# A change to a kernel

A Trainium2 kernel in Tile for eight cores. Each change is traced through the code before it is run; then its result is given, and at the end why.

## The inputs

From the reference program:

~~~python
kernel_name = 'mk_sandwich_d1_jaxref_r2_dba93c'
_drawn_inputs = setup_float32
def setup_float32(seed: int=0):
    np.random.seed(seed)
    _w = jnp.asarray
    def _L0_attn_setup():
        import math
        import jax, jax.numpy as jnp
        import numpy as np
        B, S, D, H = (2, 1024, 512, 16)
        HD = D // H
        key = jax.random.key(0)
        k1, k2, k3 = jax.random.split(key, 3)
        h = jax.random.normal(k1, (B, S, D), dtype=jnp.float32)
        Wqvk = jax.random.normal(k2, (D, 3 * D), dtype=jnp.float32) * (1.0 / math.sqrt(D))
        Wo = jax.random.normal(k3, (D, D), dtype=jnp.float32) * (1.0 / math.sqrt(D))
        return {'h': h, 'Wqvk': Wqvk, 'Wo': Wo}
    _L0_attn_in = _L0_attn_setup()
    def _L0_ffn_setup():
        import jax, jax.numpy as jnp
        import numpy as np
        B, S, D_MODEL, D_FF = (4, 1024, 512, 2048)
        def _quantum_transform(hidden, theta, w_real, w_imag):
            imag = w_imag * jnp.sin(theta + hidden * 0.1)
            quantum_phase = jnp.cos(theta) * w_real + jnp.sin(theta) * w_imag
            return hidden + quantum_phase * imag * 0.1
        key = jax.random.key(0)
        ks = jax.random.split(key, 8)
        return {'x': jax.random.normal(ks[0], (B, S, D_MODEL), dtype=jnp.float32), 'W1': jax.random.normal(ks[1], (D_MODEL, D_FF), dtype=jnp.float32) * (1.0 / np.sqrt(D_MODEL)), 'b1': jnp.zeros((D_FF,), dtype=jnp.float32), 'quantum_phases': jax.random.normal(ks[2], (D_FF,), dtype=jnp.float32) * (2.0 * np.pi), 'quantum_weights_real': jax.random.normal(ks[3], (D_FF,), dtype=jnp.float32) * 0.1, 'quantum_weights_imag': jax.random.normal(ks[4], (D_FF,), dtype=jnp.float32) * 0.1, 'W2': jax.random.normal(ks[5], (D_FF, D_MODEL), dtype=jnp.float32) * (1.0 / np.sqrt(D_FF)), 'b2': jnp.zeros((D_MODEL,), dtype=jnp.float32)}
    _L0_ffn_in = _L0_ffn_setup()
    _d = {'L0_attn_h': _L0_attn_in['h'], 'L0_attn_Wqvk': _L0_attn_in['Wqvk'], 'L0_attn_Wo': _L0_attn_in['Wo'], 'L0_ffn_W1': _L0_ffn_in['W1'], 'L0_ffn_b1': _L0_ffn_in['b1'], 'L0_ffn_quantum_phases': _L0_ffn_in['quantum_phases'], 'L0_ffn_quantum_weights_real': _L0_ffn_in['quantum_weights_real'], 'L0_ffn_quantum_weights_imag': _L0_ffn_in['quantum_weights_imag'], 'L0_ffn_W2': _L0_ffn_in['W2'], 'L0_ffn_b2': _L0_ffn_in['b2']}
    _x0 = _d['L0_attn_h']
    _d['L0_attn_h'] = jax.random.normal(jax.random.fold_in(jax.random.key(0), 1), (8, 1024, 512), dtype=_x0.dtype)
    del _x0
    return _d
def setup_float32(seed=0):
    import zlib
    import numpy as np
    out = dict(_drawn_inputs(seed))
    spreads = {'L0_ffn_b1': (0.0, 0.1), 'L0_ffn_b2': (0.0, 0.1)}
    factors = {'L0_ffn_quantum_phases': 8.0,
     'L0_ffn_quantum_weights_real': 39.4,
     'L0_ffn_quantum_weights_imag': 8.0}
    for name, (base, spread) in spreads.items():
        noise = np.random.default_rng([zlib.crc32(name.encode()), seed]).standard_normal(out[name].shape)
        drawn = base * np.exp(spread * noise) if base else spread * noise
        out[name] = jnp.asarray(drawn.astype(out[name].dtype))
    for name, factor in factors.items():
        out[name] = (out[name] * factor).astype(out[name].dtype)
    return out
def setup_inputs():
    return {k: jnp.asarray(v).astype(jnp.bfloat16) for k, v in setup_float32(0).items()}
~~~

## The kernel

This version passes the check below.

~~~python
import math
import concourse.bass as bass
import concourse.tile as tile
from concourse import mybir
from concourse.kernels.custom_comms.operand import get_peer_info
from concourse.libnrt import PhysicalAddress, logical_to_physical_core_id
BF = mybir.dt.bfloat16
F32 = mybir.dt.float32
F16 = mybir.dt.float16
ACT = mybir.ActivationFunctionType
ALU = mybir.AluOpType
S, D, H, HD, FF = 1024, 512, 16, 32, 2048
NT = S // 128
NK = D // 128
NF = FF // 128
EPS = 1e-5
SCALE = 1.0 / math.sqrt(D)
TWO_PI = 6.283185
I32, I16 = mybir.dt.int32, mybir.dt.int16
TURN = 65536.0
LIMIT = 60.0
NORM_DELAY = 8000
def input_shard_spec():
    return {"L0_attn_h": (("core_a", "core_b", "hbm"), None, None)}
def kernel(tc, ins, outs):
    nc = tc.nc
    out = outs[0]
    x_d = ins["L0_attn_h"]
    with (
        tc.sbuf_pool(name="const", bufs=1) as cp,
        tc.sbuf_pool(name="act", bufs=1) as ap,
        tc.sbuf_pool(name="work", bufs=2) as wp,
        tc.sbuf_pool(name="small", bufs=6) as sp,
        tc.psum_pool(name="ps", bufs=1) as pp,
    ):
        E = mybir.EngineType
        x = ap.tile([128, NT, D], BF, name="x")
        xv = x_d[0].rearrange("(t p) d -> p t d", p=128)
        wq, wv, wk = (cp.tile([128, NK, D], BF, name=n) for n in ("wq", "wv", "wk"))
        wqv = ins["L0_attn_Wqvk"].rearrange("(k p) n -> p k n", p=128)
        wo = cp.tile([128, NK, D], BF, name="wo")
        w1 = cp.tile([128, NK, FF], BF, name="w1")
        w2 = cp.tile([128, NF, D], BF, name="w2")
        vecs = cp.tile([64, 128], BF, name="vecs")
        b2 = cp.tile([128, D], BF, name="b2")
        for t in range(4):
            (nc.sync, nc.scalar)[t % 2].dma_start(out=x[:, t, :], in_=xv[:, t, :])
        nc.sync.dma_start(out=wv[:], in_=wqv[:, :, D : 2 * D])
        nc.scalar.dma_start(out=wk[:], in_=wqv[:, :, 2 * D :])
        nc.sync.dma_start(out=wq[:], in_=wqv[:, :, 0:D])
        nc.sync.dma_start(out=x[:, 4:8, :], in_=xv[:, 4:8, :])
        for i, n in enumerate(
            ("L0_ffn_quantum_phases", "L0_ffn_quantum_weights_real", "L0_ffn_quantum_weights_imag", "L0_ffn_b1")
        ):
            nc.sync.dma_start(out=vecs[16 * i : 16 * i + 16, :], in_=ins[n].rearrange("(t p) -> t p", p=128))
        nc.sync.dma_start(out=wo[:], in_=ins["L0_attn_Wo"].rearrange("(k p) n -> p k n", p=128))
        nc.sync.dma_start(out=w1[:], in_=ins["L0_ffn_W1"].rearrange("(k p) n -> p k n", p=128))
        nc.sync.dma_start(out=w2[:], in_=ins["L0_ffn_W2"].rearrange("(k p) n -> p k n", p=128))
        nc.sync.dma_start(out=b2[:], in_=ins["L0_ffn_b2"][:].partition_broadcast(128))
        ident = cp.tile([128, 128], BF, name="ident")
        nc.vector.memset(ident[:], 1.0)
        nc.gpsimd.affine_select(
            out=ident[:], in_=ident[:], pattern=[[-1, 128]], compare_op=ALU.is_equal, fill=0.0, base=0, channel_multiplier=1
        )
        epst = cp.tile([128, 1], F32, name="epst")
        nc.vector.memset(epst[:], EPS)
        mhalf = cp.tile([128, 1], F32, name="mhalf")
        nc.vector.memset(mhalf[:], -0.5)
        v = ap.tile([128, NT, H, HD + 1], BF, name="v")
        nc.gpsimd.memset(v[:, :, :, HD : HD + 1], 1.0)
        x1 = mine = ap.tile([128, NT, D], BF, name="x1")
        o = ap.tile([128, NT, D], BF, name="o")
        warm = o[:, 0, :]
        nc.vector.memset(warm, 1.0)
        def mm_tile(dt=F32):
            t = pp.tile([128, 512], dt, name="mm", tag="mm", bufs=2)
            return t
        def low_half(i32):
            return i32.bitcast(I16).rearrange("p (n two) -> p n two", two=2)[:, :, 0]
        vt = cp.tile([128, 64], F32, name="vt")
        turns = cp.tile([128, 2, 16], F32, name="turns")
        amp = cp.tile([128, 16], F32, name="amp")
        ph, wr, wi, b1 = (vt[:, 16 * i : 16 * i + 16] for i in range(4))
        def consts():
            vt_ps = mm_tile(BF)
            nc.tensor.transpose(vt_ps[:, :64], vecs[:], ident[:64, :64])
            nc.vector.tensor_copy(vt[:], vt_ps[:, :64])
            for c in range(2):
                nc.vector.tensor_scalar(turns[:, c, :], ph, TURN / (2 * math.pi), c * TURN / 4, ALU.mult, ALU.add)
        def amplitudes():
            sc_i = cp.tile([128, 2, 16], I32, name="sc_i")
            nc.vector.tensor_copy(sc_i[:], turns[:])
            sc = cp.tile([128, 2, 16], F32, name="sc")
            sin = nc.scalar.activation(
                sc[:],
                low_half(sc_i[:].rearrange("p a b -> p (a b)")).rearrange("p (a b) -> p a b", a=2),
                ACT.Sin,
                scale=TWO_PI / TURN,
            )
            chain("sin", sin)
            tmp = cp.tile([128, 16], F32, name="tmp")
            nc.vector.tensor_mul(amp[:], sc[:, 1, :], wr)
            nc.vector.tensor_mul(tmp[:], sc[:, 0, :], wi)
            nc.vector.tensor_add(amp[:], amp[:], tmp[:])
            nc.vector.tensor_mul(amp[:], amp[:], wi)
            nc.vector.tensor_scalar(amp[:], amp[:], 0.1, None, ALU.mult)
        fill = []
        clock = [0.0]
        credit = [0.0]
        def add(cost, fn, label=None):
            fill.append((0.0, cost, fn, label))
        def put(delay, cost, fn):
            fill.insert(0, (clock[0] + delay, cost, fn, None))
        def do(item):
            fill.remove(item)
            item[2]()
            clock[0] += item[1]
        def run(budget):
            credit[0] += budget
            while credit[0] > 0:
                item = next((f for f in fill if f[0] <= clock[0]), None)
                if item is None:
                    credit[0] = 0.0
                elif credit[0] > 0.5 * item[1]:
                    do(item)
                    credit[0] -= item[1]
                else:
                    break
        def finish():
            while fill:
                do(next((f for f in fill if f[0] <= clock[0]), fill[0]))
        def need(label):
            for item in [f for f in fill if f[3] == label]:
                do(item)
        def moments(src):
            st = sp.tile([128, 6], F32, name="st")
            nc.vector.bn_stats(st[:], src)
            mv = sp.tile([128, 2], F32, name="mv")
            nc.vector.bn_aggr(mv[:], st[:])
            return mv
        def stats(src):
            mv = moments(src)
            rs = sp.tile([128, 1], F32, name="rs")
            ve = sp.tile([128, 1], F32, name="ve")
            nc.gpsimd.tensor_scalar(ve[:], mv[:, 1:2], EPS, None, ALU.add)
            nc.gpsimd.tensor_tensor(rs[:], ve[:], mhalf[:], ALU.pow)
            return mv, rs
        def stats_sqrt(src):
            mv = moments(src)
            rs = sp.tile([128, 1], F32, name="rs")
            chain("sqrt", nc.scalar.activation(rs[:], mv[:, 1:2], ACT.Sqrt, bias=epst[:]))
            nc.vector.reciprocal(rs[:], rs[:])
            return mv, rs
        def normed(src, mv, rs, name, on_act=False):
            xn = wp.tile([128, D], BF, name=name, tag=name, bufs=2 if name == "yn" else 4)
            if on_act:
                nm = sp.tile([128, 1], F32, name="nm")
                nc.gpsimd.tensor_scalar(nm[:], mv[:, 0:1], rs[:], -1.0, ALU.mult, ALU.mult)
                nc.scalar.activation(xn[:], src, ACT.Identity, bias=nm[:], scale=rs[:])
            else:
                nc.vector.tensor_scalar(xn[:], src, mv[:, 0:1], rs[:], ALU.subtract, ALU.mult)
            return xn
        def transp(src, dst, on_act=False):
            ps = mm_tile(BF)
            for k in range(NK):
                nc.tensor.transpose(ps[:, k * 128 : k * 128 + 128], src[:, k * 128 : k * 128 + 128], ident[:])
            (nc.scalar.copy if on_act else nc.vector.tensor_copy)(dst, ps[:].rearrange("p (k n) -> p k n", k=NK))
        def matmuls(pairs, evac, label=None):
            def group():
                ps = mm_tile()
                for n, (lhsT, rhs) in enumerate(pairs):
                    nc.tensor.matmul(
                        ps[:], lhsT() if callable(lhsT) else lhsT, rhs, start=n == 0, stop=n == len(pairs) - 1
                    )
                evac(ps)
            add(265 * len(pairs), group, label)
        xnT = [ap.tile([128, NK, 512], BF, name=f"xnT{g}", tag=f"xnT{g}", bufs=1) for g in range(2)]
        qT = ap.tile([128, 4, S], BF, name="qT", tag="wide0", bufs=1)
        kT = ap.tile([128, 4, S], BF, name="kT", tag="wide1", bufs=1)
        def ln1(g):
            out = []
            for t in range(4):
                src = x[:, g * 4 + t, :]
                xn = normed(src, *(stats if g else stats_sqrt)(src), "xa")
                out.append(lambda xn=xn, t=t: transp(xn, xnT[g][:, :, t * 128 : t * 128 + 128], g == 0))
            return out
        def proj_qk(g, hg):
            c = hg * 128
            for w, dst in ((wk, kT), (wq, qT)):
                matmuls(
                    [(w[:, k, c : c + 128], xnT[g][:, k, :]) for k in range(NK)],
                    lambda ps, dst=dst: (nc.scalar.copy if g == 0 and hg == 0 else nc.vector.tensor_copy)(
                        dst[:, hg, g * 512 : g * 512 + 512], ps[:]
                    ),
                    f"qk{g}{hg}",
                )
        def proj_v(g, t):
            matmuls(
                [(xnT[g][:, k, t * 128 : t * 128 + 128], wv[:, k, :]) for k in range(NK)],
                lambda ps: nc.scalar.copy(v[:, g * 4 + t, :, 0:HD], ps[:].rearrange("p (h e) -> p h e", h=H)),
                f"v{g * 4 + t}",
            )
        prev = {}
        def chain(kind, inst):
            if prev.get("kind", kind) != kind:
                prev["wall"] = prev["last"]
            if "wall" in prev:
                tc.add_manual_dep(
                    inst.ins,
                    prev["wall"].ins.name,
                    mybir.DependencyInfo(mybir.DependencyClass.NoSync, mybir.DependencyReason.DATA),
                    reason="few table switches",
                )
            prev["kind"], prev["last"] = kind, inst
        def scores(unit):
            n = len(unit)
            pt = wp.tile([128, 4, 512], BF, name="pt", tag="pt", bufs=6)
            pss = [pp.tile([128, 2, 512], F32, name="scp", tag="scp", bufs=3) for _ in range(2)]
            for c, (i, hg, tb) in enumerate(unit):
                for j in range(4):
                    nc.tensor.matmul(
                        pss[j // 2][:, j % 2, c * 128 : c * 128 + 128],
                        kT[32 * j : 32 * j + 32, hg, tb * 128 : tb * 128 + 128],
                        qT[32 * j : 32 * j + 32, hg, i * 128 : i * 128 + 128],
                        start=True,
                        stop=True,
                    )
            for half in range(2):
                ex = nc.scalar.activation(
                    pt[:, 2 * half : 2 * half + 2, : n * 128], pss[half][:, :, : n * 128], ACT.Exp, scale=SCALE
                )
                chain("exp", ex)
            for c, (i, hg, tb) in enumerate(unit):
                if i == tb:
                    dg = pt[:, :, c * 128 : c * 128 + 128]
                    nc.gpsimd.affine_select(
                        out=dg, in_=dg, pattern=[[0, 4], [1, 128]], compare_op=ALU.is_ge, fill=0.0, base=0, channel_multiplier=-1
                    )
            return pt
        rcs = cp.tile([128, NT, H], F32, name="rcs")
        def attn_out(part, where):
            po = mm_tile()
            m = len(part)
            for n, (i, hg) in enumerate(part):
                for j in range(4):
                    for tb in range(i + 1):
                        pt, c = where[i, hg, tb]
                        nc.tensor.matmul(
                            po[:, n * 132 + j * 33 : n * 132 + j * 33 + 33],
                            pt[:, j, c * 128 : c * 128 + 128],
                            v[:, tb, hg * 4 + j, :],
                            start=tb == 0,
                            stop=tb == i,
                        )
            pv = po[:, : m * 132].rearrange("p (n h e) -> p n h e", n=m, h=4)
            i, hg = part[0]
            if m == 1 or part[1][1] == hg:
                rc = rcs[:, i : i + m, hg * 4 : hg * 4 + 4]
            else:
                rc = rcs[:, i, hg * 4 : (hg + m) * 4].rearrange("p (n h) -> p n h", n=m)
            nc.vector.reciprocal(rc, pv[:, :, :, HD])
            if m == 1 or part[1][1] == hg:
                dst = o[:, i : i + m, hg * 128 : hg * 128 + 128].rearrange("p n (h e) -> p n h e", h=4)
            else:
                dst = o[:, i, hg * 128 : (hg + m) * 128].rearrange("p (n h e) -> p n h e", n=m, h=4)
            nc.vector.tensor_mul(dst, pv[:, :, :, 0:HD], rc.unsqueeze(3).broadcast_to([128, m, 4, HD]))
        def attention(triples, needs, budget, after):
            where = {}
            late = []
            count = {}
            units = [triples[u : u + 4] for u in range(0, len(triples), 4)]
            for u in range(len(units) + 2):
                for unit in units[u : u + 2]:
                    for tr in unit:
                        needs(*tr)
                if u < len(units):
                    pt = scores(units[u])
                    clock[0] += 1060
                    for c, tr in enumerate(units[u]):
                        where[tr] = (pt, c)
                    late.append([(i, hg) for i, hg, tb in units[u] if i == tb])
                for i, hg in [p for ps in late[:2] for p in ps] if u >= 1 else []:
                    need(f"v{i}")
                if u >= 2:
                    done = late.pop(0)
                    while done:
                        m = 1
                        if len(done) > 1 and (done[1][0] == done[0][0]) != (done[1][1] == done[0][1]):
                            m = 2
                        part, done = done[:m], done[m:]
                        attn_out(part, where)
                        for i, _ in part:
                            clock[0] += 4 * (i + 1) * 28
                            count[i] = count.get(i, 0) + 1
                            if count[i] == 4:
                                after(i)
                clock[0] = max(clock[0], u * 1810)
                run(budget(u))
        ok = cp.tile([128, 2, NT * H], BF, name="ok")
        def range_check():
            flat = rcs[:].rearrange("p a b -> p (a b)")
            nc.vector.tensor_scalar(ok[:, 0, :], flat, math.exp(-LIMIT), None, ALU.is_ge)
            nc.vector.tensor_scalar(ok[:, 1, :], flat, math.exp(LIMIT), None, ALU.is_le)
            nc.vector.tensor_tensor(ok[:, 0, :], ok[:, 0, :], ok[:, 1, :], ALU.mult)
        def range_flag():
            ps = mm_tile()
            nc.tensor.matmul(ps[0:1, :128], v[:, 0, 0, HD : HD + 1], ok[:, 0, :], start=True, stop=True)
            least = cp.tile([1, 1], F32, name="least")
            nc.vector.tensor_reduce(out=least[:], in_=ps[0:1, :128], axis=mybir.AxisListType.X, op=ALU.min)
            flag = cp.tile([1, 1], I32, name="flag")
            nc.vector.tensor_scalar(flag[:], least[:], 127.5, None, ALU.is_lt)
            return flag
        def exact():
            work = [wp.tile([128, 4, 512], BF, name="pt", tag="pt", bufs=6) for _ in range(2)]
            p, pT = (work[0][:, 2 * n : 2 * n + 2, :].rearrange("p a b -> p (a b)") for n in range(2))
            future = work[1][:].rearrange("p a b -> p (a b)")[:, : 15 * 128]
            slow_q = work[1][:].rearrange("p a b -> p (a b)")[:, 15 * 128 :]
            ks = slow_k[:]
            nc.gpsimd.memset(future, -3e38)
            nc.gpsimd.affine_select(
                out=future,
                in_=future,
                pattern=[[1, 15 * 128]],
                compare_op=ALU.is_gt,
                fill=0.0,
                base=-896,
                channel_multiplier=-1,
            )
            sc = pp.tile([128, 2, 512], F32, name="scp", tag="scp", bufs=3)
            po = mm_tile()
            flat = sc[:].rearrange("p a b -> p (a b)")
            pw = po[:].bitcast(BF)
            with tc.For_i(0, NT) as i, tc.For_i(0, 4) as hg:
                nc.vector.tensor_copy(
                    slow_q, qT[:, bass.ds(hg, 1), bass.ds(i * 128, 128)].rearrange("p a b -> p (a b)")
                )
                nc.vector.tensor_copy(ks, kT[:, bass.ds(hg, 1), :].rearrange("p a b -> p (a b)"))
                for j in range(4):
                    rows = slice(32 * j, 32 * j + 32)
                    for g in range(2):
                        nc.tensor.matmul(
                            sc[:, g, :], slow_q[rows, :], ks[rows, g * 512 : g * 512 + 512], start=True, stop=False
                        )
                        nc.tensor.matmul(
                            sc[:, g, :], ident[:], future[:, bass.ds(i * -128 + 896 + g * 512, 512)], start=False, stop=True
                        )
                    mx = sp.tile([128, 1], F32, name="mx", tag="mx", bufs=1)
                    nc.vector.reduce_max(out=mx[:], in_=flat, axis=mybir.AxisListType.X)
                    nc.vector.tensor_scalar(mx[:], mx[:], -SCALE, None, ALU.mult)
                    nc.scalar.activation(p, flat, ACT.Exp, bias=mx[:], scale=SCALE)
                    for tb in range(NT):
                        nc.tensor.transpose(pw[:, tb * 128 : tb * 128 + 128], p[:, tb * 128 : tb * 128 + 128], ident[:])
                    nc.vector.tensor_copy(pT, pw)
                    for tb in range(NT):
                        vv = v[:, tb, bass.ds(hg * 4 + j, 1), :].rearrange("p a b -> p (a b)")
                        nc.tensor.matmul(
                            po[:, : HD + 1], pT[:, tb * 128 : tb * 128 + 128], vv, start=tb == 0, stop=tb == NT - 1
                        )
                    rc = sp.tile([128, 1], F32, name="rce", tag="rce", bufs=1)
                    nc.vector.reciprocal(rc[:], po[:, HD : HD + 1])
                    nc.vector.tensor_scalar(
                        o[:, bass.ds(i, 1), bass.ds(hg * 128 + j * 32, 32)].rearrange("p a b -> p (a b)"),
                        po[:, :HD],
                        rc[:],
                        None,
                        ALU.mult,
                    )
            turned = sc[:, 0, :].bitcast(BF)[:, :512]
            oT, y, yn = p[:, :512], p[:, 512:], pT[:, :512]
            quarters = "p (k n) -> p k n"
            def flip(src, dst):
                for k in range(NK):
                    nc.tensor.transpose(turned[:, k * 128 : k * 128 + 128], src[:, k * 128 : k * 128 + 128], ident[:])
                nc.vector.tensor_copy(dst, turned.rearrange(quarters, k=NK))
            for g in range(2):
                with tc.For_i(0, 4) as t:
                    row = lambda a, at: a[:, bass.ds(at, 1), :].rearrange("p a b -> p (a b)")
                    flip(row(o, t + 4 * g), oT.rearrange(quarters, k=NK))
                    for k in range(NK):
                        nc.tensor.matmul(
                            sc[:, 1, :], oT[:, k * 128 : k * 128 + 128], wo[:, k, :], start=k == 0, stop=k == NK - 1
                        )
                    nc.vector.tensor_copy(y, sc[:, 1, :])
                    mv, rs = stats(y)
                    nc.vector.tensor_scalar(yn, y, mv[:, 0:1], rs[:], ALU.subtract, ALU.mult)
                    nc.vector.tensor_add(row(x1, t + 4 * g), yn, row(x, t + 4 * g))
                    nc.vector.tensor_copy(y, row(x1, t + 4 * g))
                    mv, rs = stats(y)
                    nc.vector.tensor_scalar(yn, y, mv[:, 0:1], rs[:], ALU.subtract, ALU.mult)
                    nc.vector.tensor_copy(row(xn, t), yn)
                    if g == 0:
                        flip(yn, x1nT[0][:, :, bass.ds(t * 128, 128)])
            for c in range(2):
                with tc.For_i(0, 8) as f:
                    for k in range(NK):
                        nc.tensor.matmul(
                            sc[:, 1, :],
                            w1[:, k, bass.ds(f * 128 + c * 1024, 128)],
                            x1nT[0][:, k, :],
                            start=k == 0,
                            stop=k == NK - 1,
                        )
                    ff = bass.ds(f + 8 * c, 1)
                    dst = wide[0][c][:, bass.ds(f, 1), :].rearrange("p a b -> p (a b)")
                    nc.vector.tensor_scalar(dst, sc[:, 1, :], b1[:, ff], None, ALU.add)
                    nc.vector.tensor_scalar(
                        rr[:, ff, :].rearrange("p a b -> p (a b)"),
                        dst,
                        0.1 * TURN / (2 * math.pi),
                        turns[:, 0, ff],
                        ALU.mult,
                        ALU.add,
                    )
        slow_k = cp.tile([128, S], BF, name="slow_k")
        def guard(flag):
            reg = nc.values_load(flag[:], min_val=0, max_val=1)
            with tc.If(reg != 0, preferred_fallthrough_block=False):
                exact()
        x1nT = [ap.tile([128, NK, 512], BF, name=f"x1nT{g}", tag=f"xnT{2 - g}", bufs=1) for g in range(2)]
        xn = cp.tile([128, 4, D], BF, name="xn")
        def turn2(i):
            transp(xn[:, i % 4, :], x1nT[i // 4][:, :, (i % 4) * 128 : (i % 4) * 128 + 128], i >= 4)
            turns_done.append(i)
            if len(turns_done) == 4:
                for f in range(NF):
                    ffn1(0, f)
        turns_done = []
        def post_attn(i):
            turned = []
            def tr():
                turned.append(wp.tile([128, NK, 128], BF, name="oT", tag="oT", bufs=3))
                transp(o[:, i, :], turned[0][:], i == 7)
                put(1500, 1060, mm)
            def mm():
                ps = mm_tile()
                for k in range(NK):
                    nc.tensor.matmul(ps[:], turned[0][:, k, :], wo[:, k, :], start=k == 0, stop=k == NK - 1)
                y = wp.tile([128, D], BF, name="y")
                (nc.scalar.copy if i == 7 else nc.vector.tensor_copy)(y[:], ps[:])
                yn = normed(y[:], *stats(y[:]), "yn")
                (nc.vector if i == 7 else nc.gpsimd).tensor_add(x1[:, i, :], yn[:], x[:, i, :])
                mv, rs = stats(x1[:, i, :])
                nc.vector.tensor_scalar(xn[:, i % 4, :], x1[:, i, :], mv[:, 0:1], rs[:], ALU.subtract, ALU.mult)
                if i < 4:
                    put(NORM_DELAY, 280, lambda: turn2(i))
            put(1000, 280, tr)
        wide = [
            [ap.tile([128, 8, 512], BF, name=f"hb{g}_{c}", tag=f"wide{c + 2 - 2 * g}", bufs=1) for c in range(2)]
            for g in range(2)
        ]
        hb = [[wide[g][f // 8][:, f % 8, :] for f in range(NF)] for g in range(2)]
        rr = ap.tile([128, NF, 512], I32, name="rr")
        def ffn1(g, f):
            def evac(ps):
                if f < 12 if g == 0 else f % 4 == 3:
                    nc.vector.tensor_scalar(hb[g][f], ps[:], b1[:, f : f + 1], None, ALU.add)
                else:
                    nc.scalar.activation(hb[g][f], ps[:], ACT.Identity, bias=b1[:, f : f + 1])
                nc.gpsimd.tensor_scalar(
                    rr[:, f, :], hb[g][f], 0.1 * TURN / (2 * math.pi), turns[:, 0, f : f + 1], ALU.mult, ALU.add
                )
            matmuls([(w1[:, k, f * 128 : f * 128 + 128], x1nT[g][:, k, :]) for k in range(NK)], evac, f"ffn1{g}{f // 8}")
        def ffn_act(g, f):
            s = wp.tile([128, 512], BF, name="s", tag="s", bufs=3)
            sin = nc.scalar.activation(s[:], low_half(rr[:, f, :]), ACT.Sin, scale=TWO_PI / TURN)
            chain("sin", sin)
            nc.vector.tensor_scalar(s[:], s[:], amp[:, f : f + 1], None, ALU.mult)
            nc.vector.tensor_add(hb[g][f], s[:], hb[g][f])
            nc.vector.tensor_scalar(hb[g][f], hb[g][f], 0.0, None, ALU.max)
        acc = {}
        def ffn2(i, f0, f1):
            g, t = divmod(i, 4)
            if f0 == 0:
                acc[i] = mm_tile() if i == 3 else pp.tile([128, 512], F32, name="acc", tag="scp", bufs=3)
            ps = acc[i][:]
            for f in range(f0, f1):
                nc.tensor.matmul(
                    ps, hb[g][f][:, t * 128 : t * 128 + 128], w2[:, f, :], start=f == 0, stop=f == NF - 1
                )
            if f1 == NF:
                y = wp.tile([128, D], BF, name="y")
                nc.vector.tensor_add(y[:], ps, b2[:])
                yn = normed(y[:], *(stats_sqrt if i >= 4 else stats)(y[:]), "yn")
                nc.vector.tensor_add(mine[:, i, :], yn[:], x1[:, i, :])
                gather(i)
        every = [nc.dram_tensor(f"every{i}", [8, 128, D], BF) for i in range(NT)]
        ov = out.rearrange("b (t p) d -> p b t d", p=128)
        def gather(i):
            for arm in tc.SwitchCoreId([E.Pool, E.SP], n=512):
                rank = arm.logical % 8
                base = arm.logical - rank
                def pa_of(r):
                    return PhysicalAddress.from_phys(logical_to_physical_core_id(base + r, arm.node_id_4), node_id=arm.node_id_4)
                root = pa_of(0)
                if rank == 0:
                    if i == 0:
                        cc.wait_entry_barrier(synchronizes=[])
                    nc.sync.dma_start(out=ov[:, 0, i, :], in_=mine[:, i, :])
                    inc = sum(get_peer_info(pa_of(r), root).peer_dma_mask.bit_count() for r in range(1, 8))
                    cc.wait_inc(cc.sems[i], inc, acquire=[every[i][:]])
                    nc.sync.dma_start(
                        out=out[1:8, i * 128 : i * 128 + 128, :].rearrange("b t d -> b (t d)"),
                        in_=every[i][1:8].rearrange("b t d -> b (t d)"),
                    )
                else:
                    info = get_peer_info(arm.pa, root)
                    cc.remote_dma(
                        every[i][rank],
                        mine[:, i, :],
                        remote_sem=cc.sems[i],
                        pid=root.pnc,
                        routing_id=root.rid,
                        dma_engine_mask=info.peer_dma_mask,
                    )
        with (
            tc.collective(replica_groups=[list(range(8))], shared_outs=[e[:] for e in every], sems=NT) as cc,
            tc.manual_schedule(engines={E.PE}),
        ):
            ps = mm_tile()
            for _ in range(9):
                nc.tensor.matmul(ps[:], warm[:, :128], warm, start=True, stop=True)
            turn = ln1(0)
            turn[0]()
            for t in range(4):
                if t < 3:
                    turn[t + 1]()
                proj_v(0, t)
                finish()
            proj_qk(0, 0)
            finish()
            junk = sp.tile([128, 1], F32, name="junk", tag="mx", bufs=1)
            chain("exp", nc.scalar.activation(junk[:], epst[:], ACT.Exp))
            turn = ln1(1)
            with tc.block(schedule_with_timeline_sim=True):
                proj_qk(0, 1)
                for fn in turn:
                    add(280, fn)
                proj_qk(0, 2)
                proj_qk(0, 3)
                add(60, consts)
                for hg in range(4):
                    proj_qk(1, hg)
                for t in range(4):
                    proj_v(1, t)
                def needs(i, hg, tb):
                    need(f"qk{i // 4}{hg}")
                    need(f"qk{tb // 4}{hg}")
                triples = [(i, hg, tb) for p in (0, 2, 4) for hg in range(4) for i in (p, p + 1) for tb in range(i + 1)]
                triples += [(i, hg, tb) for i in (6, 7) for hg in range(4) for tb in range(i + 1)]
                attention(triples, needs, lambda u: 950, lambda i: post_attn(i) if i < 7 else None)
                range_check()
                run(1100)
                flag = range_flag()
                run(3000)
                guard(flag)
                post_attn(7)
                finish()
                amplitudes()
                for f in range(NF):
                    ffn_act(0, f)
            for f in range(0, NF, 4):
                for i in range(4):
                    ffn2(i, f, f + 4)
                    if f == 8 and i < 3:
                        turn2(4 + i)
                    if f == 12 and i == 0:
                        turn2(7)
            for f in range(NF):
                ffn1(1, f)
            finish()
            for f in range(NF):
                ffn_act(1, f)
            for i in range(4, 8):
                ffn2(i, 0, NF)
~~~

## The check

Each version is built for the chip and then run in the instruction-level simulator with its race detector on. The run must end, and the outputs must be finite and agree with the reference within bounds. A version can fail by a data race, a semaphore race, a deadlock, NaN or inf, wrong values, a read of memory that it has not written, or a refusal by the build. The simulator fills memory that was never written with NaN and refuses most reads of bytes that still belong to an earlier tile. Tile gives a tile its slot at its first write; tiles of one tag take their slots in the order in which the code first writes them, while other ready work may be reordered; a deadlock over slots is found when the kernel is built. The race detector takes semaphore waits and drains, with what follows from them, as order. Queue order serves between TensorE's matmuls and transposes, except in the row-tile case below; on another engine it does not order a compute instruction's write after an earlier compute instruction's read, whatever the distance. It also counts as data races, when nothing orders them, two engines on one PSUM bank and 32-partition quadrant, reads included; two matmuls from different row tiles of one tiling mode into one bank and quadrant; and two Pool instructions in which different Q7 cores both read or both write the same 16 partitions, the cores being counted from each operand's start partition. A wait on an engine's compute instruction covers its earlier compute instructions. Most reads of SBUF or PSUM bytes last written under another tensor's name are refused, padding included.

## Change 1, to the kernel above

~~~diff
--- before.py
+++ after.py
@@ -132,6 +132,7 @@
         def need(label):
             for item in [f for f in fill if f[3] == label]:
                 do(item)
+                credit[0] -= item[1]
         def moments(src):
             st = sp.tile([128, 6], F32, name="st")
             nc.vector.bn_stats(st[:], src)
@@ -165,9 +166,9 @@
             for k in range(NK):
                 nc.tensor.transpose(ps[:, k * 128 : k * 128 + 128], src[:, k * 128 : k * 128 + 128], ident[:])
             (nc.scalar.copy if on_act else nc.vector.tensor_copy)(dst, ps[:].rearrange("p (k n) -> p k n", k=NK))
-        def matmuls(pairs, evac, label=None):
+        def matmuls(pairs, evac, label=None, wide_ps=False):
             def group():
-                ps = mm_tile()
+                ps = pp.tile([128, 512], F32, name="acc", tag="scp", bufs=3) if wide_ps else mm_tile()
                 for n, (lhsT, rhs) in enumerate(pairs):
                     nc.tensor.matmul(
                         ps[:], lhsT() if callable(lhsT) else lhsT, rhs, start=n == 0, stop=n == len(pairs) - 1
@@ -212,24 +213,26 @@
                     reason="few table switches",
                 )
             prev["kind"], prev["last"] = kind, inst
-        def scores(unit):
+        def scores(unit, between):
             n = len(unit)
             pt = wp.tile([128, 4, 512], BF, name="pt", tag="pt", bufs=6)
             pss = [pp.tile([128, 2, 512], F32, name="scp", tag="scp", bufs=3) for _ in range(2)]
-            for c, (i, hg, tb) in enumerate(unit):
-                for j in range(4):
-                    nc.tensor.matmul(
-                        pss[j // 2][:, j % 2, c * 128 : c * 128 + 128],
-                        kT[32 * j : 32 * j + 32, hg, tb * 128 : tb * 128 + 128],
-                        qT[32 * j : 32 * j + 32, hg, i * 128 : i * 128 + 128],
-                        start=True,
-                        stop=True,
-                    )
             for half in range(2):
+                for c, (i, hg, tb) in enumerate(unit):
+                    for j in (2 * half, 2 * half + 1):
+                        nc.tensor.matmul(
+                            pss[half][:, j % 2, c * 128 : c * 128 + 128],
+                            kT[32 * j : 32 * j + 32, hg, tb * 128 : tb * 128 + 128],
+                            qT[32 * j : 32 * j + 32, hg, i * 128 : i * 128 + 128],
+                            start=True,
+                            stop=True,
+                        )
                 ex = nc.scalar.activation(
                     pt[:, 2 * half : 2 * half + 2, : n * 128], pss[half][:, :, : n * 128], ACT.Exp, scale=SCALE
                 )
                 chain("exp", ex)
+                if half == 0:
+                    between()
             for c, (i, hg, tb) in enumerate(unit):
                 if i == tb:
                     dg = pt[:, :, c * 128 : c * 128 + 128]
@@ -274,7 +277,7 @@
                     for tr in unit:
                         needs(*tr)
                 if u < len(units):
-                    pt = scores(units[u])
+                    pt = scores(units[u], lambda: run(budget(u) / 2))
                     clock[0] += 1060
                     for c, tr in enumerate(units[u]):
                         where[tr] = (pt, c)
@@ -295,7 +298,7 @@
                             if count[i] == 4:
                                 after(i)
                 clock[0] = max(clock[0], u * 1810)
-                run(budget(u))
+                run(budget(u) / 2 if u < len(units) else budget(u))
         ok = cp.tile([128, 2, NT * H], BF, name="ok")
         def range_check():
             flat = rcs[:].rearrange("p a b -> p (a b)")
@@ -326,7 +329,7 @@
                 base=-896,
                 channel_multiplier=-1,
             )
-            sc = pp.tile([128, 2, 512], F32, name="scp", tag="scp", bufs=3)
+            sc = acc[0]
             po = mm_tile()
             flat = sc[:].rearrange("p a b -> p (a b)")
             pw = po[:].bitcast(BF)
@@ -411,9 +414,27 @@
                         ALU.mult,
                         ALU.add,
                     )
+                    s = wp.tile([128, 512], BF, name="s", tag="s", bufs=3)
+                    angle = low_half(rr[:, ff, :].rearrange("p a b -> p (a b)"))
+                    nc.scalar.activation(s[:], angle, ACT.Sin, scale=TWO_PI / TURN)
+                    nc.vector.tensor_scalar(s[:], s[:], amp[:, ff], None, ALU.mult)
+                    nc.vector.tensor_add(dst, s[:], dst)
+                    nc.vector.tensor_scalar(dst, dst, 0.0, None, ALU.max)
+            for t in range(4):
+                nc.tensor.matmul(
+                    bank(t), wide[0][0][:, 0, t * 128 : t * 128 + 128], w2[:, 0, :], start=True, stop=False
+                )
+            with tc.For_i(1, 8) as f:
+                for t in range(4):
+                    nc.tensor.matmul(
+                        bank(t),
+                        wide[0][0][:, bass.ds(f, 1), t * 128 : t * 128 + 128].rearrange("p a b -> p (a b)"),
+                        w2[:, bass.ds(f, 1), :].rearrange("p a b -> p (a b)"),
+                        start=False,
+                        stop=False,
+                    )
         slow_k = cp.tile([128, S], BF, name="slow_k")
-        def guard(flag):
-            reg = nc.values_load(flag[:], min_val=0, max_val=1)
+        def guard(reg):
             with tc.If(reg != 0, preferred_fallthrough_block=False):
                 exact()
         x1nT = [ap.tile([128, NK, 512], BF, name=f"x1nT{g}", tag=f"xnT{2 - g}", bufs=1) for g in range(2)]
@@ -459,7 +480,7 @@
                 nc.gpsimd.tensor_scalar(
                     rr[:, f, :], hb[g][f], 0.1 * TURN / (2 * math.pi), turns[:, 0, f : f + 1], ALU.mult, ALU.add
                 )
-            matmuls([(w1[:, k, f * 128 : f * 128 + 128], x1nT[g][:, k, :]) for k in range(NK)], evac, f"ffn1{g}{f // 8}")
+            matmuls([(w1[:, k, f * 128 : f * 128 + 128], x1nT[g][:, k, :]) for k in range(NK)], evac, f"ffn1{g}{f // 8}", g == 1 and f % 5 > 1)
         def ffn_act(g, f):
             s = wp.tile([128, 512], BF, name="s", tag="s", bufs=3)
             sin = nc.scalar.activation(s[:], low_half(rr[:, f, :]), ACT.Sin, scale=TWO_PI / TURN)
@@ -468,11 +489,13 @@
             nc.vector.tensor_add(hb[g][f], s[:], hb[g][f])
             nc.vector.tensor_scalar(hb[g][f], hb[g][f], 0.0, None, ALU.max)
         acc = {}
+        def bank(i):
+            return acc[i][:] if i == 3 else acc[i][:, 0, :]
         def ffn2(i, f0, f1):
             g, t = divmod(i, 4)
             if f0 == 0:
-                acc[i] = mm_tile() if i == 3 else pp.tile([128, 512], F32, name="acc", tag="scp", bufs=3)
-            ps = acc[i][:]
+                acc[i] = mm_tile() if i == 3 else pp.tile([128, 2, 512], F32, name="acc", tag="scp", bufs=3)
+            ps = bank(i)
             for f in range(f0, f1):
                 nc.tensor.matmul(
                     ps, hb[g][f][:, t * 128 : t * 128 + 128], w2[:, f, :], start=f == 0, stop=f == NF - 1
@@ -551,14 +574,15 @@
                 range_check()
                 run(1100)
                 flag = range_flag()
-                run(3000)
-                guard(flag)
                 post_attn(7)
                 finish()
+                reg = nc.values_load(flag[:], min_val=0, max_val=1)
                 amplitudes()
                 for f in range(NF):
                     ffn_act(0, f)
             for f in range(0, NF, 4):
+                if f == 8:
+                    guard(reg)
                 for i in range(4):
                     ffn2(i, f, f + 4)
                     if f == 8 and i < 3:
~~~

### Trace

1. The diff, in order.
- `need`: subtracts each forced item's cost from `credit[0]`. No buffer, only the order in which the code emits work.
- `matmuls`: new `wide_ps`, taking a one-bank tile in tag `scp` in place of `mm`.
- `scores`: emits j=0,1, Exp, `between()`, then j=2,3, Exp.
- `attention`: the budget of 950 becomes 475 inside `scores` and 475 at the end of the trip.
- `exact`: `sc = acc[0]`; Sin, amp and relu are redone on `wide[0][c]`; FFN2 partials for f 0..7 are rebuilt in `bank(t)`.
- `guard` takes a register.
- `ffn1`: `wide_ps` for g=1, f%5>1.
- `bank`, `ffn2`: `acc` becomes [128,2,512] for i≠3.
- Main: `run(3000)` and the early guard are removed; `values_load` comes after `finish()`; the guard sits at f==8.

2. PSUM. `mm` has 2 slots of 1 bank and `scp` has 3 of 2 banks: 8 banks, as before. With acc[0..2] in `scp` and acc[3] in `mm`, one `mm` slot remains for `po` in `exact` and for `turn2`. `ffn1(1,f)` takes `scp` only after the f=12 round, whose `tensor_add(y[:], ps, b2[:])` reads acc[0..2] and frees them. PE needs no slot whose release lies behind it. Closed.

3. Does the later guard find its data? `qT`/`kT` hold tags wide0/wide1, which `hb[1]` first writes in `ffn1(1,..)`, after the guard. `x1nT[1]` (tag xnT1) is first written by `turn2(4)`, after `ffn2(0,8,12)`, so also after it. `exact` leaves `xn` with rows 4..7, which `turn2(4+i)` reads. `amp` is written by `amplitudes()` before. The rebuilt partials start with `start=True` at f=0 and loop over 1..7; f=8 then continues with start False. The sums agree. Whether `bitcast` takes the register-held offset of `rr[:, ff, :]` is not in the printed lines.

4. Row tiles in `scores`. j=0 and j=1 write `pss[0][:, 0]` and `pss[0][:, 1]`, two banks; j=2 and 3 write the two banks of `pss[1]`. For different c the same j, and so the same row tile, returns to the bank. The Exp on `pss[0]` reads neither bank of `pss[1]`. Within one unit, no two row tiles share a bank. Closed.

5. Emission order is the remaining place. Transposes into `xnT[1]` are added by `for fn in turn: add(280, fn)` with label None. So `need` never forces them, yet `proj_qk(1,hg)` reads `xnT[g][:, k, :]`, all 512 columns. Question: are all four transposes emitted before `need("qk10")`? Only `run` can do so, and `run` acts only while `credit[0] > 0`.

6. When is qk10 needed? p=0 gives 4·3=12 triples, p=2 gives 4·7=28, so (4,0,0) is triple 40, in unit 10. The loop asks over `units[u : u + 2]`, so `need("qk10")` runs at the start of u=9.

7. Credit by hand. One projection costs 265·4=1060, and each label has two.
- u=0: units 0 and 1 reach hg 1 and 2, so qk01 and qk02 are forced: −4240. Two runs of 475: −3290. Nothing is emitted.
- u=1: unit 2 reaches hg 3: −5410, then −4460.
- u=2: −3510. u=3: −2560. u=4: −1610. Here unit 2 is popped and `after(0)`, `after(1)` put two `tr` items at the front, due 1000 later.
- u=5: −660.

8. u=6: −185, then 290. The clock has moved by more than 1000 (1060 per trip), so a `tr` is ready and stands first: 290 > 140, done, credit 10. The next needs more than 140: break. Its `mm` is put for X+1500, X being the clock.

9. u=7, first half: 485. The second `tr` runs: 205. The first `mm` is not due (clock X+560 after this `tr`), so the first ready item is turn 0: 205 > 140, credit −75. Second half: 400. The clock is X+840+1060+336=X+2236, so `mm` is ready and first; it costs 1060 and 400 > 530 fails: break. The transposes behind it are not looked at.

10. u=8, first half: 875 > 530, one `mm` runs, −185. Second half: 290; the other `mm` (due X+1780) is first, 290 > 530 fails: break.

11. u=9: `need("qk10")` emits `proj_qk(1,0)` at once. Only turn 0 has been emitted, so columns 0..127 of `xnT[1]` are written and 128..511 are not. The matmuls for kT and qT read all 512. The other transposes come later in the code and so become writes that follow this read. Nothing in this kernel repairs it: Tile itself draws no dependency from a read to a write not yet emitted.

12. Could those bytes be valid by another writer? Tag xnT1 has bufs=1 and its earliest tile is `xnT[1]`; `x1nT[1]` comes far later. Columns 128..511 are written by no one before. Without the new debit, u=0 alone would leave 950 of credit, enough for three transposes, and u=1 would emit the fourth; the added `credit[0] -= item[1]` is what moves them behind the read.

13. `values_load` after `finish()` reads `flag`, written in `range_flag` earlier; closed. `finish` empties `fill` whatever the credit is.

14. Weighing. The order in steps 7 to 11 is fixed when the code is traced, so the fault holds on every schedule, well before any moved guard matters. The matmuls of `proj_qk(1,0)` will read SBUF bytes of `xnT[1]` never written. The forecast is a read of unwritten memory.

Verdict before the run: it reads memory that it has not written, or goes out of bounds (chance of passing: 4 in 100).

### Result

The version read memory that it had not written, or went out of bounds.

~~~text
concourse.bass_interp.WorkerFailure: Worker process crashed during simulation: 1 (exit code 1), 2 (exit code 1), 3 (exit code 1), 4 (exit code 1), 5 (exit code 1), 6 (exit code 1), 7 (exit code 1), 8 (exit code 1)
Worker 1 raised RuntimeError: Attempt to read data for sbuf tensor xnT1_150 (id: 25) accessed memory that's partially uninitialized
(The other workers' errors are in this exception's `raised`, and on stderr.)
~~~

## Trying a fix

Steps 7 to 11 found this fault. The message's `xnT1_150` is their `xnT[1]`, partially uninitialized because only turn 0 was emitted; step 12 names the added `credit[0] -= item[1]` as the trigger. The repair must restore credit for all four transposes before `need("qk10")`.

~~~diff
--- before.py
+++ after.py
@@ -133,5 +133,4 @@
             for item in [f for f in fill if f[3] == label]:
                 do(item)
-                credit[0] -= item[1]
         def moments(src):
             st = sp.tile([128, 6], F32, name="st")
~~~

Without the debit, turns 0 to 2 are emitted at u=0 and turn 3 at u=1, before any `qk10`. By hand count `mm` and `turn2` of rows 0 to 3 are emitted by u=19, before `after(4)` at u=21, so no `xn` row is overwritten early; a label on the transposes alone would leave that risk. Split budgets stay. The moved guard, its register-held `bitcast` and its rebuilt sums remain untested. Chance of passing: 77 in 100.

The patched version passed the check.

The run confirms that freeing forced work of its charge lets the transposes into `xnT[1]` out in time; the patched version was not run on a chip. It cures the fault but gives up the debit. "The repair must restore credit" is too strong: a label forced before `need("qk10")` would emit them at any credit. That is the place to mend, since the order still rests on budgets, as does `turn2(i - 4)` before `mm` of row i. The pass does not show whether the guard's arm was taken.

## Why change 1 failed

The deciding rule is Tile's, not the chip's: a dependency follows emission order, so a write emitted later cannot feed this read. No label tied the transposes to their readers; before the change they were early only because forced work was free.

A chip would be harmed: the matmuls would take stale SBUF bytes into `kT` and `qT`, and nothing recomputes those projections.

The trace in hindsight. The forecast of the trace was right, by the true cause. Steps 5 to 11 decided it, and recounting gives the same credits.

One detail in step 10 is false: "the other `mm` (due X+1780)". The `mm` due at X+1780 stood at the front and ran; the one left was due at X+1500. It was ready either way, and 290 > 530 still fails.

Step 3 left open whether `bitcast` takes the register-held offset of `rr[:, ff, :]`; the builder's lines are not printed. The runs show that it was built, and do not settle whether the value read is right. The failing run did not reach the moved guard; the patched version passed with it in place, but nothing printed says that `exact` was executed.

To carry over. When a change alters the budget that decides when queued work is emitted, check that the unlabelled producers of each forced item are still emitted before it, or are forced with it; here the credit had to be run trip by trip up to the first forced reader.
